# A change to a kernel

A Trainium2 kernel in raw Bass. Each change is traced through the code before it is run; then its result is given, and at the end why.

## The inputs

From the reference program:

~~~python
kernel_name = 'mk_perceiver_d1_seqx_r4_47a45c'
~~~

The reference program's inputs, by name, type and shape:

~~~text
x: float32 [16, 64, 256]
ctx_1024: float32 [16, 256, 256]
L0_xattn_Wq: float32 [256, 256]
L0_xattn_bq: float32 [256]
L0_xattn_Wk: float32 [256, 256]
L0_xattn_bk: float32 [256]
L0_xattn_Wv: float32 [256, 256]
L0_xattn_bv: float32 [256]
L0_xattn_Wo: float32 [256, 256]
L0_xattn_bo: float32 [256]
L0_attn_W_qkv: float32 [768, 256]
L0_attn_b_qkv: float32 [768]
L0_attn_W_lat: float32 [16, 16]
L0_attn_b_lat: float32 [16]
L0_attn_W_proj: float32 [256, 256]
L0_attn_b_proj: float32 [256]
L0_ffn_router_w: float32 [256, 8]
L0_ffn_router_b: float32 [8]
L0_ffn_expert_up: float32 [8, 1024, 256]
L0_ffn_expert_down: float32 [8, 256, 1024]
~~~

## The kernel

This version passes the check below. Parts that the changes do not touch are left out, as marked.

~~~python
from contextlib import ExitStack
import numpy as np
import concourse.bass as bass
from concourse import mybir
F32 = mybir.dt.float32
BF16 = mybir.dt.bfloat16
U32 = mybir.dt.uint32
ALU = mybir.AluOpType
ACT = mybir.ActivationFunctionType
AX_X = mybir.AxisListType.X
P = 128
B, L, D = 16, 64, 256
LC = 256
H = 16
HD = D // H
T = B * L // P
BT = P // L
KC = D // P
G = 4
NJ = KC * G
E, DFF = 8, 1024
FC = DFF // P
EPS = 1e-5
SCALE = HD ** -0.5
MASKED = -1e30
EVALS = 5
ND = 5
ROWS = {0: 8, T - 1: 7}
COMMON = 5
def thirds(a, b):
    n = b - a
    ends = [a, a + (n + 2) // 3, a + (n + 2) // 3 + (n + 1) // 3, b]
    return list(zip(ends, ends[1:]))
def dve_rows(t):
    return thirds(0, ROWS.get(t, COMMON))
def act_rows(t):
    return [(5, 8), (8, 12), (12, 16)] if ROWS.get(t, COMMON) == 5 else thirds(ROWS[t], BT * NJ)
MAX_BLOCKS = 2 * B * L // P + E - 1
NEWTON = 24
OFF_BY = 1e-3
C3 = 2.0
ORDER = {
    "PE": """
        B:warm_turn2 C:turn2 F:v1+ B:flag C:attend2 B:again0 F:stats B:tau B:weights0 F:norm B:again1 B:weights1 F:queries B:attend
        C:proj B:out F:keys B:norm2 C:router B:qkv F:scores0 F:scores1 B:latent B:warm_windows B:windows F:scores2 F:warm_scores3 C:logits F:scores3
        F:v0""",
    "ACT": """
        C:turn2 F:stats C:attend2 M:sums00 M:sums01 B:weights0 M:sums02 F:norm M:sums10 B:weights1 M:sums11 M:sums12
        B:attend M:sums20 M:sums21 M:sums22 B:norm2 F:keys M:sums30 C:router B:qkv F:scores0 B:latent F:scores1
        M:sums31 M:sums32 F:scores2 F:scores3 B:exp2 M:sums40 M:sums41 M:sums42""",
    "DVE": """
        B:tau F:stats M:sums00 F:norm B:weights0 M:sums01 M:sums02 M:update0 B:weights1 F:queries M:sums10 M:sums11
        M:sums12 M:update1 M:sums20 C:proj B:out M:sums21 B:norm2 C:norm3 M:sums22 M:update2 B:qkv M:sums30 M:sums31
        M:sums32 B:latent F:start0 B:windows M:update3 C:logits M:sums40 B:sum2 F:start1 M:sums41 M:sums42 F:v0
        M:update4 M:general F:v1""",
    "POOL": """
        F:stats C:proj B:out C:router C:logits F:xb F:start0 B:windows B:sum2 F:start1""",
}
ORDER = {engine: [tuple(x.split(":")) for x in text.split()] for engine, text in ORDER.items()}
LAG = {"F": 0, "M": 1, "B": 2, "C": 3}
DRAIN = {
    "PE": """
        C:turn2:5 F:v1:7 C:attend2:5 B:flag:6 B:again0:6 B:tau:6 B:weights0:6 R:rank:0 B:again1:6 B:weights1:6 C:proj:5
        B:attend:6 B:out:6 C:router:5 B:norm2:6 B:qkv:6 E:turn:0 C:logits:5 B:latent:6 E:turn:1 E:up0:0 E:up1:0
        B:windows:6 E:up2:0 E:up3:0 B:flag:7 E:down0:0 E:down1:0 E:down2:0 E:turn:2 B:again0:7 B:tau:7 E:down3:0
        B:weights0:7 E:up0:1 E:up1:1 C:turn2:6 E:up2:1 B:again1:7 E:up3:1 B:weights1:7 E:down0:1 C:attend2:6
        B:attend:7 C:proj:6 B:out:7 E:down1:1 E:down2:1 E:down3:1 B:norm2:7 C:router:6 E:up0:2 B:qkv:7 E:up1:2
        C:logits:6 B:latent:7 E:up2:2 E:up3:2 B:windows:7 E:down0:2 E:down1:2 E:down2:2 E:turn:3 E:down3:2 E:up0:3
        E:up1:3 E:up2:3 E:up3:3 E:down0:3 E:down1:3 C:turn2:7 R:rank:1 E:down2:3 E:down3:3 E:turn:4 C:attend2:7
        E:up0:4 E:up1:4 E:up2:4 E:up3:4 C:proj:7 E:down0:4 E:down1:4 E:turn:5 E:down2:4 E:down3:4 E:turn:6 E:up0:5
        C:router:7 E:up1:5 C:logits:7 E:up2:5 E:up3:5 E:down0:5 E:down1:5 E:up0:6 E:up1:6 R:rank:2 E:down2:5 E:down3:5
        E:up2:6 E:up3:6 E:down0:6 E:down1:6 E:turn:7 E:down2:6 E:up0:7 E:down3:6 E:up1:7 E:up2:7 E:up3:7 E:down0:7
        E:down1:7 E:down2:7 E:down3:7""",
    "ACT": """
        C:turn2:5 C:attend2:5 M:sums00:7 M:sums01:7 R:exp:0 B:weights0:6 M:sums02:7 M:sums10:7 M:sums11:7 M:sums12:7
        B:weights1:6 M:sums20:7 M:sums21:7 M:sums22:7 B:attend:6 M:sums30:7 M:sums31:7 M:sums32:7 B:norm2:6 C:router:5
        M:sums40:7 B:qkv:6 M:sums41:7 M:sums42:7 B:latent:6 E:gelu0:0 E:gelu1:0 B:exp2:6 B:weights0:7 C:turn2:6
        E:gelu0:1 E:gelu1:1 B:weights1:7 E:load:2 C:attend2:6 B:attend:7 B:norm2:7 C:router:6 E:load:3 B:qkv:7
        B:latent:7 E:load:4 E:load:5 E:gelu0:2 E:gelu1:2 R:exp:1 B:exp2:7 E:gelu0:3 E:load:6 E:gelu1:3 C:turn2:7
        C:attend2:7 E:gelu0:4 E:gelu1:4 C:router:7 E:load:7 E:gelu0:5 R:exp:2 E:gelu1:5 E:gelu0:6 E:gelu1:6 E:gelu0:7
        E:gelu1:7""",
    "DVE": """
        M:sums00:7 B:tau:6 R:greatest:0 M:sums01:7 M:sums02:7 R:choose:0 M:update0:7 B:weights0:6 M:sums10:7 R:place:0
        M:sums11:7 M:sums12:7 M:update1:7 B:weights1:6 C:proj:5 M:sums20:7 M:sums21:7 M:sums22:7 M:update2:7
        M:sums30:7 M:sums31:7 B:out:6 C:norm3:5 M:sums32:7 B:norm2:6 M:update3:7 M:sums40:7 B:qkv:6 E:tokens:0
        M:sums41:7 M:sums42:7 E:turned:0 B:latent:6 E:turned:1 C:logits:5 M:update4:7 M:general:7 B:windows:6 B:tau:7
        B:sum2:6 E:gate:0 E:turned:2 B:weights0:7 B:weights1:7 C:proj:6 B:out:7 C:norm3:6 B:norm2:7 E:gate:1 B:qkv:7
        C:logits:6 R:greatest:1 B:latent:7 B:windows:7 E:turned:3 E:gate:2 B:sum2:7 R:choose:1 R:place:1 E:turned:4
        E:gate:3 C:proj:7 E:turned:5 C:norm3:7 E:gate:4 E:turned:6 C:logits:7 R:greatest:2 R:choose:2 R:place:2
        E:gate:5 E:turned:7 E:gate:6 R:blocks:2 E:gate:7""",
    "POOL": """
        R:send0:0 R:send1:0 R:send2:0 R:send3:0 R:send4:0 C:proj:5 B:out:6 C:router:5 B:windows:6 B:sum2:6 E:add:0
        C:proj:6 B:out:7 C:router:6 E:add:1 B:windows:7 B:sum2:7 E:add:2 E:add:3 C:proj:7 R:send0:1 R:send1:1 E:add:4
        C:router:7 R:send0:2 E:add:5 E:add:6 E:add:7""",
}
BANKS = {
    "norm": {"xnT": 0}, "queries": {"q": 1}, "keys": {"k0": 2, "k1": 3}, "v0": {"v0": 2}, "v1": {"v1": 1},
    "scores0": {"s0": 0, "s1": 1}, "scores1": {"s2": 2, "s3": 3}, "scores2": {"s4": 0, "s5": 1},
    "scores3": {"s6": 2, "s7": 3}, "weights0": {"t0": 4, "t1": 5, "t2": 6, "t3": 7},
    "weights1": {"t4": 4, "t5": 5, "t6": 6, "t7": 7}, "attend": {"av": 4}, "out": {"wo": 5},
    "norm2": {"x2T": 6}, "qkv": {"qk": 7, "v": 4}, "latent": {"kl": 5, "vl": 6},
    "windows": {"l0": 7, "l1": 4, "l2": 5, "l3": 6}, "turn2": {"u0": 4, "u1": 5, "u2": 6, "u3": 7},
    "attend2": {"av2": 6}, "proj": {"pr": 6}, "router": {"x3T": 5}, "logits": {"rt": 4},
    "flag": {"fl": 3}, "tau": {"uT": 3},
    "rank": {"rk": 1}, "turn": {"et": 1}, "up0": {"eh0": 0}, "up2": {"eh1": 1}, "down0": {"ed": 2},
}
def lag(stage, step):
    return LAG[stage] + step.count("+")
def plan(engine):
    whole = [(stage, step.strip("+"), p - lag(stage, step)) for p in range(T) for stage, step in ORDER[engine] if p >= lag(stage, step)]
    return whole + [(stage, step, int(t)) for stage, step, t in (x.split(":") for x in DRAIN[engine].split())]
PLAN = {engine: plan(engine) for engine in ORDER}
FILLS = {bank: [(name, t) for _, step, t in PLAN["PE"] for name, at in BANKS.get(step, {}).items() if at == bank] for bank in range(8)}
WHERE = {fill: (bank, k) for bank, fills in FILLS.items() for k, fill in enumerate(fills)}
BANK = {name: at for step in BANKS.values() for name, at in step.items()}
def fills_till(name, t):
    return WHERE[name, t][1] + 1
WARM = {"warm_scores3": ("s7", 1), "warm_turn2": ("fl", 3), "warm_windows": ("l0", 1)}
STARTS = 4
LEVELS = [4] + [7] * (EVALS - 2) + [5]
READY = [2] + [5] * (EVALS - 1)
def level(it, k):
    return sum(LEVELS[:it]) + k + 1
PER = {"update_step": sum(LEVELS), "start_step": 2 * STARTS, "stats": 2,
       "sum_act": 3 * EVALS, "sum_dve": 3 * EVALS, "off_step": 3}
ZEROED = 5
PARTS = [(0, 5), (5, T - 1), (T - 1, T)]
EARLY = 8
CAP = T + 1
ROW = D + 1 + E
KEPT_LAG = 5
A0, A1, A2 = -0.0272, 1.527, 1.368
G0, G1 = 0.00693, 0.4176
def program(nc, a, out):
    with ExitStack() as ctx:
        def sb(name, shape, dt=F32):
            return ctx.enter_context(nc.sbuf_tensor(name, shape, dt))
        sems = {}
        def sem(name):
            if name not in sems:
                sems[name] = ctx.enter_context(nc.semaphore(name))
            return sems[name]
        def due(name, t, k=1):
            return sem(name), PER.get(name, 1) * t + k
        bank = [ctx.enter_context(nc.psum_tensor(f"bank{i}", [P, 512], F32)) for i in range(8)]
        def ps(name):
            return bank[BANK[name]]
        def full(name, t):
            return sem(f"bank{BANK[name]}_full"), fills_till(name, t)
        def filled(name):
            return sem(f"bank{BANK[name]}_full"), 1
        def emptied(name):
            return sem(f"bank{BANK[name]}_free"), 1
        def read_out(name, t):
            return sem(f"bank{BANK[name]}_free"), fills_till(name, t)
        def wait_free(pe, name, t):
            before = fills_till(name, t) - 1
            if before:
                pe.wait_ge(sem(f"bank{BANK[name]}_free"), before)
# ... lines 160 to 177 left out
        ident = sb("ident", [P, P])
# ... lines 179 to 212 left out
        flag = sb("flag", [P, 1], U32)
# ... lines 214 to 234 left out
        logits = sb("logits", [P, T, E])
# ... lines 236 to 263 left out
        lists = nc.dram_tensor("lists", (E * CAP * P, ROW), F32).ap()
# ... lines 265 to 270 left out
        def w_d(name):
            return a[name].rearrange("(c p) n -> p c n", p=P)
# ... lines 273 to 282 left out
        def whole(x):
            return x[tuple(slice(None) for _ in x.shape)]
        def sp_front(sp, n, i):
            t = 2 * n + i
            if not (isinstance(n, int) and n == 0):
                sp.wait_ge(*due("xb", t - 2))
                sp.wait_ge(*due("xn1", t - 2))
                sp.wait_ge(*full("k1", t - 2))
                sp.wait_ge(*full("v0", t - 2))
                sp.wait_ge(*full("v1", t - 2))
            sp.dma_start(xin[i][:, :], x_d[bass.ds(t, 1), :, :].rearrange("t p d -> p (t d)")).then_inc(sem(f"x_in{i}"), 16)
            sp.dma_start(ctxT[i][:, :, :], c_d[:, :, bass.ds(t * (BT * LC), BT * LC)]).then_inc(sem(f"ctx_in{i}"), 16)
        def sp_keep(sp, t):
            sp.wait_ge(*read_out("pr", t))
            sp.dma_start(out_d[t, :, :], x2[:, :]).then_inc(sem("x_kept"), 16)
        def ln_stats(dve, n, x, t):
            dve.bn_stats(out=ln[n]["st"][:, :], in_=x).then_inc(sem(f"ln{n}_stats"), 1)
            dve.wait_ge(*due(f"ln{n}_stats", t))
            parted(dve)
            dve.bn_aggr(out=ln[n]["mv"][:, :], in_=ln[n]["st"][:, :]).then_inc(sem(f"ln{n}_mean"), 1)
        def ln_rstd(pool, n, t):
            pool.wait_ge(*due(f"ln{n}_mean", t))
            parted(pool)
            pool.tensor_scalar(ln[n]["ve"][:, :], ln[n]["mv"][:, 1:2], EPS, 1.0, ALU.add, ALU.mult).then_inc(sem(f"ln{n}_var"), 1)
            pool.wait_ge(*due(f"ln{n}_var", t))
            pool.tensor_tensor(ln[n]["rstd"][:, :], ln[n]["ve"][:, :], nhalf[:, :], op=ALU.pow).then_inc(sem(f"ln{n}_rstd"), 1)
        def ln_apply(dve, n, y, x, t, done):
            dve.wait_ge(*due(f"ln{n}_rstd", t))
            dve.tensor_scalar(y, x, ln[n]["mv"][:, 0:1], ln[n]["rstd"][:, :], ALU.subtract, ALU.mult).then_inc(sem(done), 1)
        def after_first(t):
            return not (isinstance(t, int) and t == 0)
        mm = nc.tensor.matmul
        def transposed(dst, src):
            for c in range(KC):
                last = nc.tensor.transpose(dst[:, c * P:(c + 1) * P], src[:, c * P:(c + 1) * P], ident[:, :])
            return last
        def times(dst, xT, w, width=D):
            for c in range(KC):
                last = mm(dst[:, 0:width], xT[:, c, :], w[:, c, :], start=(c == 0), stop=(c == KC - 1))
            return last
        def parted(eng):
            eng.sem_inc(sem(f"parted_{eng.engine.name}"), 1)
        def pe_front(pe, step, t, n, i):
            if step == "norm":
                if t == 0:
                    pe.wait_ge(sem("w_ident"), 16)
                pe.wait_ge(*due("xn1", t))
                wait_free(pe, "xnT", t)
                transposed(ps("xnT"), xn1).then_inc(*filled("xnT"))
            if step == "queries":
                if t == 0:
                    pe.wait_ge(sem("w_q"), 16)
                pe.wait_ge(*read_out("xnT", t))
                wait_free(pe, "q", t)
                for c in range(KC):
# ... lines 338 to 377 left out
        def pe_back(pe, step, t, i):
            if step == "flag":
                pe.wait_ge(*due("off_step", t, 3))
                wait_free(pe, "fl", t)
                mm(ps("fl")[:, 0:1], ones[:, :], far[:, :], start=True, stop=True).then_inc(*filled("fl"))
            if step in ("again0", "again1"):
                b = int(step[-1])
# ... lines 385 to 392 left out
            if step == "tau":
                pe.wait_ge(*due("tau", t))
                wait_free(pe, "uT", t)
                nc.tensor.transpose(ps("uT")[:, 0:P], u_out[:, :, :].rearrange("p g n -> p (g n)"), ident[:, :]).then_inc(*filled("uT"))
            if step in ("weights0", "weights1"):
# ... lines 398 to 402 left out
                for c in range(KC):
                    for g in range(G):
# ... lines 405 to 407 left out
                        if c == KC - 1:
                            last.then_inc(*filled(f"t{b * G + g}"))
            if step == "attend":
                for m in range(G, 2 * G):
                    pe.wait_ge(*read_out(f"t{m}", t))
# ... lines 413 to 423 left out
            if step == "out":
                pe.wait_ge(*read_out("av", t))
                wait_free(pe, "wo", t)
                times(ps("wo"), oT, wo).then_inc(*filled("wo"))
            if step == "norm2":
                pe.wait_ge(*due("xn2", t))
                wait_free(pe, "x2T", t)
                transposed(ps("x2T"), xn2).then_inc(*filled("x2T"))
            if step == "qkv":
                pe.wait_ge(*read_out("x2T", t))
                for f, first, count in (("qk", 0, 2 * KC), ("v", 2 * KC, KC)):
# ... lines 435 to 439 left out
                    last.then_inc(*filled(f))
            if step == "latent":
                pe.wait_ge(*read_out("qk", t))
                wait_free(pe, "kl", t)
# ... lines 444 to 451 left out
                last.then_inc(*filled("vl"))
            if step == "windows":
                pe.wait_ge(*read_out("qk", t))
                pe.wait_ge(*read_out("kl", t))
                for g in range(G):
                    wait_free(pe, f"l{g}", t)
                for m in range(BT * KC):
                    b, c = divmod(m, KC)
                    for g in range(G):
                        last = mm(ps(f"l{g}")[:, m * L:(m + 1) * L],
                                  q2[32 * g:32 * g + 32, c, b, :, :].rearrange("p h q -> p (h q)"),
                                  klT[32 * g:32 * g + 32, c, b * L:(b + 1) * L], start=True, stop=True)
                        if m == BT * KC - 1:
                            last.then_inc(*filled(f"l{g}"))
            if step == "turn2":
                pe.wait_ge(*due("weights2", t))
                parted(pe)
                for g in range(G):
                    wait_free(pe, f"u{g}", t)
                    parted(pe)
                    for n in range(BT * KC):
                        last = nc.tensor.transpose(ps(f"u{g}")[0:L, n * P:(n + 1) * P], a2[:, g, n, :], ident[:, :])
                    last.then_inc(*filled(f"u{g}"))
            if step == "attend2":
                pe.wait_ge(*read_out("vl", t))
                parted(pe)
                for g in range(G):
                    pe.wait_ge(*read_out(f"u{g}", t))
                parted(pe)
                wait_free(pe, "av2", t)
                parted(pe)
                for b in range(BT):
                    for c in range(KC):
                        for g in range(G):
                            for par in range(2):
                                last = mm(ps("av2")[32 * g:32 * g + 32, c * P + b * L:c * P + (b + 1) * L],
                                          vz2[:, b, par, c * P + 32 * g:c * P + 32 * g + 32],
                                          a2T[:, g, b * KC + c, par * L:(par + 1) * L],
                                          start=(par == 0), stop=(par == 1))
                last.then_inc(*filled("av2"))
            if step == "proj":
                pe.wait_ge(*read_out("av2", t))
                wait_free(pe, "pr", t)
                times(ps("pr"), o2T, wproj).then_inc(*filled("pr"))
            if step == "router":
                pe.wait_ge(*due("xn3", t))
                wait_free(pe, "x3T", t)
                transposed(ps("x3T"), xn3).then_inc(*filled("x3T"))
            if step == "logits":
                pe.wait_ge(*read_out("x3T", t))
                wait_free(pe, "rt", t)
                times(ps("rt"), xn3T, wr, E).then_inc(*filled("rt"))
        def flat(x):
            return x.rearrange("p a b -> p (a b)")
        def flat3(x):
            return x.rearrange("p a b c -> p (a b c)")
        def act_front(act, step, t, n, i):
            if step == "norm":
                act.wait_ge(*full("xnT", t))
                if after_first(t):
                    act.wait_ge(*full("q", t - 1))
                act.activation(flat(xn1T[:, :, :]), ps("xnT")[:, 0:D], ACT.Copy).then_inc(*emptied("xnT"))
            if step == "keys":
                if t == 0:
                    act.wait_ge(sem("w_bq"), 32)
                for c in range(KC):
                    act.wait_ge(*full(f"k{c}", t))
                    if c == 0 and not (isinstance(n, int) and n == 0):
                        act.wait_ge(*full("t7", t - 2))
                    act.activation(kT[i][:, c, :], ps(f"k{c}")[:, :], ACT.Identity, bias=bqk[:, KC + c:KC + c + 1]).then_inc(*emptied(f"k{c}"))
# ... lines 522 to 526 left out
        def act_back(act, step, t, i):
            if step in ("weights0", "weights1"):
                for m in range(G * int(step[-1]), G * int(step[-1]) + G, 2):
                    act.wait_ge(*full(f"t{m}", t))
                    if m == 0 and after_first(t):
                        act.wait_ge(*full("av", t - 1))
                    act.activation(flat3(aT[:, m, :, :, :]), ps(f"t{m}")[:, :], ACT.Relu).then_inc(*emptied(f"t{m}"))
            if step == "attend":
                act.wait_ge(*full("av", t))
                if after_first(t):
                    act.wait_ge(*full("wo", t - 1))
                act.activation(flat(oT[:, :, :]), ps("av")[:, 0:D], ACT.Copy).then_inc(*emptied("av"))
            if step == "norm2":
                act.wait_ge(*full("x2T", t))
                if after_first(t):
                    act.wait_ge(*full("v", t - 1))
                act.activation(flat(xn2T[:, :, :]), ps("x2T")[:, 0:D], ACT.Copy).then_inc(*emptied("x2T"))
            if step == "qkv":
                act.wait_ge(*full("v", t))
                if after_first(t):
                    act.wait_ge(*full("vl", t - 1))
                for c in range(KC):
                    last = act.activation(v2T[:, c, :], ps("v")[:, c * P:(c + 1) * P], ACT.Identity,
                                          bias=bqkv[:, 2 * KC + c:2 * KC + c + 1])
                last.then_inc(*emptied("v"))
            if step == "latent":
                act.wait_ge(*full("kl", t))
                if after_first(t):
                    for g in range(G):
                        act.wait_ge(*full(f"l{g}", t - 1))
# ... lines 557 to 560 left out
            if step == "turn2":
                for g in range(G):
                    act.wait_ge(*full(f"u{g}", t))
                    if g == 0 and after_first(t):
                        act.wait_ge(*full("av2", t - 1))
                    act.activation(flat(a2T[:, g, :, :]), ps(f"u{g}")[0:L, :], ACT.Copy).then_inc(*emptied(f"u{g}"))
            if step == "attend2":
                act.wait_ge(*full("av2", t))
                if after_first(t):
                    act.wait_ge(*full("pr", t - 1))
                act.activation(flat(o2T[:, :, :]), ps("av2")[:, 0:D], ACT.Copy).then_inc(*emptied("av2"))
            if step == "router":
                act.wait_ge(*full("x3T", t))
                if after_first(t):
                    act.wait_ge(*full("rt", t - 1))
                act.activation(flat(xn3T[:, :, :]), ps("x3T")[:, 0:D], ACT.Copy).then_inc(*emptied("x3T"))
        def act_evals(act, it, half, t, i):
            if it == 0:
# ... lines 579 to 590 left out
        def masked_bias(dve, dst, bias, name):
            for par in range(2):
                last = dve.tensor_scalar(dst[:, par, :].rearrange("p (c b) -> p c b", c=KC), bias.unsqueeze(2).to_broadcast([P, KC, BT]), parity[:, par:par + 1], 1.0, ALU.mult, ALU.mult)
            last.then_inc(sem(name), 1)
            dve.wait_ge(sem(name), 1)
        def masked_queries(dve, dst, name, bias):
            for par in range(2):
                last = dve.scalar_tensor_tensor(out=dst[:, :, :, par, :].rearrange("p c b q -> p (c b) q"), in0=ps(name)[:, 0:KC * P].rearrange("p (n q) -> p n q", n=KC * BT),
                                                scalar=parity[:, par:par + 1],
                                                in1=bias[:, par, :].unsqueeze(2).to_broadcast([P, KC * BT, L]),
                                                op0=ALU.mult, op1=ALU.add)
            return last
        def heads_of(x, par):
            return x.rearrange("p (h two d) -> p h two d", two=2, d=HD)[:, :, par, :]
        def dve_front(dve, step, t, n, i):
# ... lines 606 to 610 left out
            if step == "norm":
                if after_first(t):
                    dve.wait_ge(*full("xnT", t - 1))
                ln_apply(dve, 0, xn1[:, 0:D], xin[i][:, :], t, "xn1")
            if step == "queries":
# ... lines 616 to 636 left out
        def dve_back(dve, step, t, n, i):
            if step == "tau":
                dve_general_run(dve, t, i)
                dve.sem_inc(sem("tau"), 1)
# ... lines 641 to 687 left out
            if step == "proj":
                dve.wait_ge(*full("pr", t))
                dve.wait_ge(*due("x1b", t))
                if after_first(t):
                    dve.wait_ge(sem("x_kept"), 16 * t)
                dve.tensor_tensor(x2[:, :], ps("pr")[:, 0:D], x1b[:, :], op=ALU.add).then_inc(*emptied("pr"))
                dve.wait_ge(*read_out("pr", t))
                ln_stats(dve, 2, x2[:, :], t)
            if step == "norm3":
                if after_first(t):
                    dve.wait_ge(*full("x3T", t - 1))
                    dve.wait_ge(*due("x3_kept", t - 1))
                ln_apply(dve, 2, xn3[:, :], x2[:, :], t, "xn3")
            if step == "logits":
                dve.wait_ge(*full("rt", t))
                dve.tensor_tensor(logits[:, bass.ds(t, 1), :].rearrange("p t e -> p (t e)"), ps("rt")[:, 0:E], brr[:, :], op=ALU.add).then_inc(*emptied("rt"))
        def dve_stats(dve, b, t, i):
            for g in range(G):
                dve.wait_ge(*read_out(f"s{b * G + g}", t))
            for j in range(NJ):
                last = dve.bn_stats(out=st[i][:, b, j, :], in_=s_sb[i][:, b, j, :])
            last.then_inc(sem("stats"), 1)
        def dve_evals(dve, it, half, t, i):
            if it == 0:
# ... lines 712 to 724 left out
        def by_group(x):
            return x.rearrange("p (b g c) -> p b g c", b=BT, c=KC)
        def dve_update(dve, it, t):
            def rows(x):
                return x.rearrange("p b j -> p (b j)")
            def link(k, ins):
                ins.then_inc(sem("update_step"), 1)
                dve.wait_ge(*due("update_step", t, level(it, k)))
# ... lines 733 to 761 left out
        def dve_general(dve, t, i):
            dve.wait_ge(*due("update_step", t, level(EVALS - 1, LEVELS[-1] - 1)))
            dve.tensor_scalar(off16[:, :], f_it[:, EVALS - 1, :, :].rearrange("p b j -> p (b j)"), 1.0, 1.0, ALU.subtract, ALU.mult).then_inc(sem("off_step"), 1)
            dve.wait_ge(*due("off_step", t, 1))
            dve.tensor_reduce(off[:, :], off16[:, :], axis=AX_X, op=ALU.max, apply_absolute_value=True).then_inc(sem("off_step"), 1)
            dve.wait_ge(*due("off_step", t, 2))
            dve.tensor_scalar(far[:, :], off[:, :], OFF_BY, 1.0, ALU.is_gt, ALU.mult).then_inc(sem("off_step"), 1)
        def dve_general_run(dve, t, i):
            dve.wait_ge(*full("fl", t))
            dve.tensor_copy(flag[:, :], ps("fl")[:, 0:1]).then_inc(*emptied("fl"))
            dve.wait_ge(*read_out("fl", t))
            parted(dve)
            rows_far = dve.value_load(flag[0:1, 0:1], min_val=0, max_val=P)
# ... lines 775 to 803 left out
        def pool_start(pool, b, t, i):
            def link(k, ins):
                ins.then_inc(sem("start_step"), 1)
                pool.wait_ge(*due("start_step", t, STARTS * b + k))
                parted(pool)
            mean2, squares, root, curved, center, near, far = [guess[:, b, m, :] for m in range(7)]
            halves = st[i][:, b, :, :]
            pool.wait_ge(*due("stats", t, b + 1))
            pool.tensor_tensor(mean2, halves[:, :, 1], halves[:, :, 4], op=ALU.add)
            link(1, pool.tensor_tensor(squares, halves[:, :, 2], halves[:, :, 5], op=ALU.add))
# ... lines 814 to 820 left out
        def pool_front(pool, step, t, n, i):
            if step == "stats":
                ln_rstd(pool, 0, t)
            if step in ("start0", "start1"):
                pool_start(pool, int(step[-1]), t, i)
            if step == "xb":
# ... lines 827 to 832 left out
                pool.wait_ge(sem(f"x_in{i}"), n * 16 + 16)
                if not (isinstance(n, int) and n == 0):
                    pool.wait_ge(*read_out("wo", t - 2))
                pool.tensor_tensor(xb[i][:, :], xin[i][:, :], bor[:, :], op=ALU.add).then_inc(sem("xb"), 1)
        def pool_back(pool, step, t, n, i):
            if step == "out":
                ln_rstd(pool, 1, t)
                if after_first(t):
                    pool.wait_ge(*read_out("pr", t - 1))
                pool.tensor_tensor(x1b[:, :], x1[:, :], bpr[:, :], op=ALU.add).then_inc(sem("x1b"), 1)
            if step == "windows":
                pool.wait_ge(*due("max2", t))
                pool.tensor_tensor(e2[:, :, :, :].rearrange("p g n k -> p (g n) k"), a2[:, :, :, :].rearrange("p g n k -> p (g n) k"),
                                   mx2[:, :, :].rearrange("p g n -> p (g n)").unsqueeze(2).to_broadcast([P, G * BT * KC, L]),
                                   op=ALU.subtract).then_inc(sem("shifted2"), 1)
            if step == "sum2":
                pool.wait_ge(*due("rsum2", t))
                pool.tensor_tensor(a2[:, :, :, :].rearrange("p g n k -> p (g n) k"), e2[:, :, :, :].rearrange("p g n k -> p (g n) k"),
                                   rs2[:, :, :].rearrange("p g n -> p (g n)").unsqueeze(2).to_broadcast([P, G * BT * KC, L]),
                                   op=ALU.mult).then_inc(sem("weights2"), 1)
            if step == "proj":
                ln_rstd(pool, 2, t)
            if step == "router":
                pool.wait_ge(*due("xn3", t))
                pool.tensor_copy(x3_all[:, t, 0:D], xn3[:, :]).then_inc(sem("x3_kept"), 1)
        def pe_warm(pe, step, t):
            name, times_over = WARM[step]
            wait_free(pe, name, t)
            for _ in range(times_over):
                mm(ps(name)[:, :], ident[:, :], flat(wk[:, :, :]), start=True, stop=True)
        def pe_step(pe, stage, step, t):
            if step in WARM:
                return pe_warm(pe, step, t)
            if stage == "F":
                pe_front(pe, step, t, *divmod(t, 2))
            if stage in "BC":
                pe_back(pe, step, t, t % 2)
            if stage == "R":
                pe_route(pe, step, t)
            if stage == "E":
                pe_early(pe, step, t)
        def act_step(act, stage, step, t):
            if stage == "F":
                act_front(act, step, t, *divmod(t, 2))
            if stage == "M":
                act_evals(act, int(step[4]), int(step[5]), t, t % 2)
            if stage in "BC":
                act_back(act, step, t, t % 2)
            if stage == "R":
                act_route(act, step, t)
            if stage == "E":
                act_early(act, step, t)
        def dve_step(dve, stage, step, t):
            if stage == "F":
                dve_front(dve, step, t, *divmod(t, 2))
            if stage == "M":
                if step.startswith("sums"):
                    dve_evals(dve, int(step[4]), int(step[5]), t, t % 2)
                elif step.startswith("update"):
                    dve_update(dve, int(step[6]), t)
                else:
                    dve_general(dve, t, t % 2)
            if stage in "BC":
# ... lines 896 to 900 left out
        def pool_step(pool, stage, step, t):
            if stage == "F":
                pool_front(pool, step, t, *divmod(t, 2))
            if stage in "BC":
                pool_back(pool, step, t, *divmod(t, 2))
            if stage == "R":
                pool_route(pool, step, t)
            if stage == "E":
                pool_early(pool, step, t)
        def passes(eng, engine, one_step, before_back=None):
            back = False
            for stage, step, t in PLAN[engine]:
                if stage == "B" and not back:
                    back = True
                    eng.wait_ge(sem("w_back"), 16 * len(loads_back))
                    if before_back:
                        before_back(eng)
                one_step(eng, stage, step, t)
        route_steps = [0]
        def link(dve, ins):
            ins.then_inc(sem("route_step"), 1)
            route_steps[0] += 1
            dve.wait_ge(sem("route_step"), route_steps[0])
        def tiled(x):
            return x.rearrange("p (t e) -> p t e", e=E)
        def act_route(act, step, part):
            t0, t1 = PARTS[part]
            act.wait_ge(sem("logits_shifted"), part + 1)
            act.activation(flat(ex3[:, t0:t1, :]), flat(rt_a[:, t0:t1, :]), ACT.Exp).then_inc(sem("router_exp"), 1)
        def dve_route(dve, step, part):
            if step == "greatest":
                dve_greatest(dve, part)
            if step == "choose":
                dve_choose(dve, part)
            if step == "place":
                dve_place(dve, part)
            if step == "blocks":
                dve_blocks(dve)
        def dve_greatest(dve, part):
            t0, t1 = PARTS[part]
            dve.wait_ge(*read_out("rt", t1 - 1))
            link(dve, dve.tensor_reduce(rt_r[:, 0, t0:t1], logits[:, t0:t1, :], axis=AX_X, op=ALU.max))
            dve.tensor_tensor(rt_a[:, t0:t1, :], logits[:, t0:t1, :], rt_r[:, 0, t0:t1].unsqueeze(2).to_broadcast([P, t1 - t0, E]),
                              op=ALU.subtract).then_inc(sem("logits_shifted"), 1)
        def dve_choose(dve, part):
            t0, t1 = PARTS[part]
            def per_tile(k):
                return rt_r[:, k, t0:t1]
            def spread(k):
                return rt_r[:, k, t0:t1].unsqueeze(2).to_broadcast([P, t1 - t0, E])
            def of(x):
                return x[:, t0:t1, :]
# ... lines 953 to 993 left out
        def dve_blocks(dve):
            link(dve, dve.tensor_tensor(count[:, 4, :], held[:, 1, :], count[:, 7, :], op=ALU.add))
            link(dve, dve.tensor_tensor(count[:, 0, :], count[:, 4, :], floor[:, :], op=ALU.subtract))
            link(dve, dve.tensor_tensor(over[:, :, :], count[:, 0, :].unsqueeze(2).to_broadcast([P, E, T - 1]),
                                        steps[:, :].unsqueeze(1).to_broadcast([P, E, T - 1]), op=ALU.is_gt))
            link(dve, dve.tensor_reduce(count[:, 1, :], over[:, :, :], axis=AX_X, op=ALU.add))
            link(dve, dve.tensor_scalar(count[:, 2, :], count[:, 1, :], 1.0, 1.0, ALU.add, ALU.mult))
            link(dve, dve.tensor_tensor(summed[:, :, :], count[:, 2, :].unsqueeze(1).to_broadcast([P, E, E]), before8[:, :, :], op=ALU.mult))
            link(dve, dve.tensor_reduce(count[:, 3, :], summed[:, :, :], axis=AX_X, op=ALU.add))
            dve.tensor_copy(blocks[:, 0:E], count[:, 2, :]).then_inc(sem("blocks"), 1)
            dve.tensor_copy(blocks[:, E:2 * E], count[:, 3, :]).then_inc(sem("blocks"), 1)
        SEEDS = {"result_ready": 1, "turned": 1, "meta": 1, "token": 1, "meta_next": 1}
        SETS = 5
        LATE = [3, 4, 5, 6, 7, 0, 1, 2]
        FIRST = [0, 1, 0, 1, 2, 3, 4, 0]
        HOME = FIRST[:]
        HOME[0], HOME[1], HOME[2] = FIRST[3], FIRST[4], FIRST[5]
        def pair(x):
            return x[:, 0:KC * DFF].rearrange("p (c f) -> p c f", c=KC), x[:, KC * DFF:].rearrange("p (f d) -> p f d", f=FC)
# ... lines 1013 to 1017 left out
        def expert_loop(eng, each_block, at_expert=None):
            eng.wait_ge(sem("blocks"), 2)
            for e in LATE:
                if at_expert:
                    at_expert(eng, e)
                n = eng.value_load(blocks[0:1, e:e + 1], min_val=1, max_val=T)
                first = eng.value_load(blocks[0:1, E + e:E + e + 1], min_val=0, max_val=MAX_BLOCKS - 1)
                with eng.Fori(0, n) as j:
                    each_block(eng, first + j, e, j + (e * CAP + (1 if e < EARLY else 0)))
        def pe_turn():
            return transposed(bank[3], xe)
        def weights_in(e):
            return sem(f"w_exp{e}"), 32
        def pe_expert_weights(pe, e):
            pe.wait_ge(sem(f"w_late{e}"), 32) if e < 3 else pe.wait_ge(*weights_in(e))
            parted(pe)
        def pe_block(pe, g, e, _):
# ... lines 1035 to 1049 left out
        def act_block(act, g, e, at):
            for h in range(2):
                act.wait_ge(sem("up"), g * 2 + (h + 1))
                act.activation(flat(hT[:, 4 * h:4 * h + 4, :]), bank[h][:, :], ACT.Gelu).then_inc(sem("hidden"), 1)
        def act_expert_weights(act, e):
            if e in (4, 5, 6):
                before = act.value_load(blocks[0:1, E + e:E + e + 1], min_val=1, max_val=MAX_BLOCKS - 1)
                act.wait_ge(sem("down"), before)
                parted(act)
                expert_up(act, e - 4, HOME[e - 4], f"w_late{e - 4}")
                expert_down(act, e - 4, HOME[e - 4], f"w_late{e - 4}")
        def dve_turned(dve, g):
            dve.wait_ge(sem("turned"), g + (1 + SEEDS["turned"]))
            dve.tensor_copy(flat(xeT[:, :, :]), bank[3][:, 0:D]).then_inc(sem("rows_turned"), 1)
            dve.wait_ge(sem("rows_in"), g * 16 + 16)
            dve.wait_ge(sem("meta"), g + SEEDS["meta"])
            dve.tensor_copy(meta_next[:, :], xe[:, D:ROW]).then_inc(sem("meta_next"), 1)
        def dve_block(dve, g, e, _):
            dve.wait_ge(sem("result_ready"), g + SEEDS["result_ready"])
            dve.wait_ge(sem("meta_next"), g + 1 + SEEDS["meta_next"])
            dve.wait_ge(sem("token"), g + SEEDS["token"])
            dve.tensor_copy(meta[:, :], meta_next[:, :]).then_inc(sem("meta"), 1)
            dve_turned(dve, g + 1)
            dve.wait_ge(sem("meta"), g + 1 + SEEDS["meta"])
            dve.wait_ge(sem("result_added"), g * 16 + 16 * (EARLY + 1))
            dve.tensor_copy(token[:, :], meta[:, 0:1]).then_inc(sem("token"), 1)
            dve.wait_ge(sem("down"), g + 1)
            dve.tensor_scalar(ye[:, :], bank[2][:, 0:D], meta[:, 1 + e:2 + e], 1.0, ALU.mult, ALU.mult).then_inc(sem("result_ready"), 1)
        def pool_block(pool, g, e, _):
            pool.wait_ge(sem("token"), g + (1 + SEEDS["token"]))
            pool.wait_ge(sem("result_ready"), g + (1 + SEEDS["result_ready"]))
            parted(pool)
            pool.indirect_dma_start(out=out, out_offset=bass.IndirectOffsetOnAxis(ap=token[:, 0:1], axis=0),
                                    in_=ye[:, :], in_offset=None, compute_op=ALU.add).then_inc(sem("result_added"), 16)
        def sp_block(sp, g, e, at):
            sp.wait_ge(sem("turned"), g + SEEDS["turned"])
            sp.wait_ge(sem("meta_next"), g + SEEDS["meta_next"])
            parted(sp)
            sp.dma_start(xe[:, :], lists_d[bass.ds(at, 1), :, :].rearrange("t p d -> p (t d)")).then_inc(sem("rows_in"), 16)
        def blocks_till(eng):
            e = LATE[-1]
            return eng.value_load(blocks[0:1, e:e + 1], min_val=1, max_val=T) + \
                eng.value_load(blocks[0:1, E + e:E + e + 1], min_val=0, max_val=MAX_BLOCKS - 1)
        def expert_up(eng, e, at=None, name=None):
            eng.dma_start(up_of[FIRST[e] if at is None else at][:, :, :], up_d[:, :, e, :]).then_inc(sem(name or f"w_exp{e}"), 16)
        def expert_down(eng, e, at=None, name=None):
            eng.dma_start(down_of[FIRST[e] if at is None else at][:, :, :], dn_d[:, :, e, :]).then_inc(sem(name or f"w_exp{e}"), 16)
        def pool_first_experts(pool):
            parted(pool)
            expert_up(pool, 0)
            expert_down(pool, 0)
            expert_up(pool, 1)
            expert_down(pool, 1)
            pool.wait_ge(sem("zeros"), 1)
            pool.dma_start(out_d[T, :, :], zeros).then_inc(sem("result_added"), 16)
            pool.tensor_copy(x3_all[:, :, D], ids[:, :]).then_inc(sem("ids_kept"), 1)
# ... lines 1106 to 1118 left out
        def pe_route(pe, step, part):
            t0, t1 = PARTS[part]
            pe.wait_ge(sem("selected"), part + 1)
            wait_free(pe, "rk", part)
            for s in range(t1 - t0):
                mm(ps("rk")[:, s * E:(t1 - t0) * E], ones[:, :] if s else earlier[:, :], selected[:, t0 * E:(t1 - s) * E],
                   start=(s == 0), stop=(s == t1 - t0 - 1))
            mm(ps("rk")[:, T * E:T * E + (t1 - t0) * E], ones[:, :], selected[:, t0 * E:t1 * E], start=True, stop=True)\
                .then_inc(*filled("rk"))
        def pool_route(pool, step, part):
            t = PARTS[part][0] + int(step[4:])
            if step == "send0":
                pool.wait_ge(sem("lists_zeroed"), 16)
                pool.wait_ge(sem("ids_kept"), 1)
                pool.wait_ge(sem("gates"), part + 1)
                pool.wait_ge(sem("slots"), 2 * part + 2)
            pool.wait_ge(*due("x3_kept", t))
            for k in range(2):
                pool.indirect_dma_start(out=lists, out_offset=bass.IndirectOffsetOnAxis(ap=list_slot[:, k, t:t + 1], axis=0),
                                        in_=x3_all[:, t, :], in_offset=None).then_inc(sem("scattered" if part else "scattered_early"), 16)
        early = s_sb[0][:, :, :, :].rearrange("p b j k -> p (b j k)")
        rows8 = early[:, 0:EARLY * ROW].rearrange("p (e r) -> p e r", e=EARLY)
# ... lines 1141 to 1143 left out
        def sp_early_rows(sp):
            sp.wait_ge(*due("tau", T - 2))
            sp.wait_ge(sem("scattered_early"), 16 * 2 * PARTS[0][1])
            sp.dma_start(rows8, lists.rearrange("(e n p) r -> n p e r", n=CAP, p=P)[0, :, 0:EARLY, :]).then_inc(sem("early_rows"), 16)
# ... lines 1148 to 1175 left out
        def act_early(act, step, e):
            if step.startswith("gelu"):
# ... lines 1178 to 1181 left out
                if e == 0 and h == 0:
                    act.wait_ge(*due("tau", T - 2))
                act.activation(flat(hT[:, 4 * h:4 * h + 4, :]), ps(f"eh{h}")[:, :], ACT.Gelu).then_inc(*emptied(f"eh{h}"))
            if step == "load":
                if FIRST[e] in FIRST[:e]:
                    act.wait_ge(*full("ed", max(k for k in range(e) if FIRST[k] == FIRST[e])))
                elif FIRST[e] == 2:
                    act.wait_ge(*due("tau", T - 1))
                else:
                    act.wait_ge(*full("av", T - 1))
# ... lines 1192 to 1207 left out
        def pool_early(pool, step, e):
            if e == 0:
                pool.wait_ge(sem("x_kept"), 16 * PARTS[0][1])
                pool.wait_ge(sem("tokens"), 1)
            pool.wait_ge(*read_out("ed", e))
            pool.indirect_dma_start(out=out, out_offset=bass.IndirectOffsetOnAxis(ap=token8[:, e:e + 1], axis=0),
                                    in_=ye8, in_offset=None, compute_op=ALU.add).then_inc(sem("result_added"), 16)
        def pool_blocks(pool):
            pool.wait_ge(sem("x_kept"), 16 * T)
            expert_loop(pool, pool_block)
# ... lines 1218 to 1240 left out
        def _(pe):
            passes(pe, "PE", pe_step)
            for i in range(4):
                pe.wait_ge(sem(f"bank{i}_free"), len(FILLS[i]))
            pe.wait_ge(sem("blocks"), 2)
            pe.wait_ge(sem("rows_in"), 16)
            pe_turn().then_inc(sem("turned"), 1)
            expert_loop(pe, pe_block, at_expert=pe_expert_weights)
        @block.scalar
        def _(act):
            for dst, src, name in loads_act:
                act.dma_start(whole(dst), src).then_inc(sem(name), 16)
            passes(act, "ACT", act_step)
            expert_loop(act, act_block, at_expert=act_expert_weights)
        @block.vector
        def _(dve):
            dve.memset(zeros, 0.0).then_inc(sem("zeros"), 1)
            dve.wait_ge(sem("zeros"), 1)
            passes(dve, "DVE", dve_step)
            for name, seed in SEEDS.items():
                dve.sem_inc(sem(name), seed)
            dve_turned(dve, 0)
            expert_loop(dve, dve_block)
        @block.gpsimd
        def _(pool):
            for dst, value in ((nhalf, -0.5), (phalf, 0.5)):
                pool.memset(whole(dst), value).then_inc(sem("halves"), 1)
            pool.wait_ge(sem("halves"), 2)
            passes(pool, "POOL", pool_step, before_back=pool_first_experts)
            pool_blocks(pool)
INPUTS = ["x", "ctxT", "wq", "wk", "wv", "wo", "wqkv", "wproj", "wlat", "wr", "bqk", "bqkv", "blatk",
          "bv", "bo", "blatv", "bproj", "br", "ident", "pick", "parity", "wbias", "order8", "earlier", "steps", "before8", "home", "blank", "floor", "ids", "upT", "downT"]
def layouts(i):
    def c(x):
        return np.ascontiguousarray(x)
    def column(b):
        return c(b.reshape(-1, P).T)
    def rows(b):
        return c(np.broadcast_to(b.reshape(1, -1), (P, b.size)))
# ... lines 1280 to 1297 left out
    return {
# ... lines 1299 to 1303 left out
        "blatk": c(np.tile(i["L0_attn_b_lat"], heads).reshape(P, 1)),
        "bv": rows(i["L0_xattn_bv"]), "bo": rows(i["L0_xattn_bo"]), "blatv": rows(np.tile(i["L0_attn_b_lat"], H)),
        "bproj": rows(i["L0_attn_b_proj"]), "br": rows(i["L0_ffn_router_b"]),
        "ident": np.eye(P, dtype=np.float32), "pick": pick, "parity": parity, "wbias": c(np.tile(wbias, (2, 1))),
        "order8": np.tile(np.arange(E, 0, -1, dtype=np.float32), (P, 1)),
        "earlier": np.triu(np.ones((P, P), np.float32), 1),
        "steps": np.tile(P * np.arange(1, T, dtype=np.float32), (P, 1)),
        "floor": np.tile(np.where(np.arange(E) < EARLY, P, 0).astype(np.float32), (P, 1)),
        "home": np.tile(P * CAP * np.arange(E, dtype=np.float32), (P, 1)),
# ... lines 1313 to 1317 left out
def kernel(**inputs):
    import concourse.bacc as bacc
    from concourse.bass_utils import run_bass_kernel_spmd
    arrays = layouts({k: np.asarray(v) for k, v in inputs.items()})
    nc = bacc.Bacc("TRN2", target_bir_lowering=False, num_devices=1)
    aps = {n: nc.dram_tensor(f"in_{n}", arrays[n].shape, F32, kind="ExternalInput").ap() for n in INPUTS}
    out = nc.dram_tensor("out", ((T + 1) * P, D), F32, kind="ExternalOutput").ap()
    program(nc, aps, out)
    got = run_bass_kernel_spmd(nc, [{f"in_{n}": arrays[n] for n in INPUTS}], core_ids=[0])
    return got.results[0]["out"][0:B * L].reshape(B, L, D)
~~~

## The check

Each version is built for the chip and then run in the instruction-level simulator with its race detector on. The run must end, and the outputs must be finite and agree with the reference within bounds. A version can fail by a data race, a semaphore race, a deadlock, NaN or inf, wrong values, a read of memory that it has not written, or a refusal by the build. The simulator fills memory that was never written with NaN and refuses most reads of bytes that still belong to an earlier tile.

## Change 1, to the kernel above

~~~diff
--- before.py
+++ after.py
@@ -41,7 +41,7 @@
 C3 = 2.0
 ORDER = {
     "PE": """
-        B:warm_turn2 C:turn2 F:v1+ B:flag C:attend2 B:again0 F:stats B:tau B:weights0 F:norm B:again1 B:weights1 F:queries B:attend
+        B:warm_turn2 C:turn2 F:v1+ C:attend2a B:flag C:attend2b B:again0 F:stats B:tau B:weights0 F:warm_norm F:norm B:again1 B:weights1 F:queries B:attend
         C:proj B:out F:keys B:norm2 C:router B:qkv F:scores0 F:scores1 B:latent B:warm_windows B:windows F:scores2 F:warm_scores3 C:logits F:scores3
         F:v0""",
     "ACT": """
@@ -60,13 +60,13 @@
 LAG = {"F": 0, "M": 1, "B": 2, "C": 3}
 DRAIN = {
     "PE": """
-        C:turn2:5 F:v1:7 C:attend2:5 B:flag:6 B:again0:6 B:tau:6 B:weights0:6 R:rank:0 B:again1:6 B:weights1:6 C:proj:5
-        B:attend:6 B:out:6 C:router:5 B:norm2:6 B:qkv:6 E:turn:0 C:logits:5 B:latent:6 E:turn:1 E:up0:0 E:up1:0
-        B:windows:6 E:up2:0 E:up3:0 B:flag:7 E:down0:0 E:down1:0 E:down2:0 E:turn:2 B:again0:7 B:tau:7 E:down3:0
-        B:weights0:7 E:up0:1 E:up1:1 C:turn2:6 E:up2:1 B:again1:7 E:up3:1 B:weights1:7 E:down0:1 C:attend2:6
-        B:attend:7 C:proj:6 B:out:7 E:down1:1 E:down2:1 E:down3:1 B:norm2:7 C:router:6 E:up0:2 B:qkv:7 E:up1:2
-        C:logits:6 B:latent:7 E:up2:2 E:up3:2 B:windows:7 E:down0:2 E:down1:2 E:down2:2 E:turn:3 E:down3:2 E:up0:3
-        E:up1:3 E:up2:3 E:up3:3 E:down0:3 E:down1:3 C:turn2:7 R:rank:1 E:down2:3 E:down3:3 E:turn:4 C:attend2:7
+        C:turn2:5 F:v1:7 C:attend2a:5 C:attend2b:5 B:flag:6 B:again0:6 B:tau:6 B:weights0:6 R:rank:0 B:again1:6
+        B:weights1:6 C:proj:5 B:attend:6 B:out:6 C:router:5 B:norm2:6 B:qkv:6 E:turn:0 C:logits:5 B:latent:6 E:turn:1
+        E:up0:0 E:up1:0 B:windows:6 E:up2:0 E:up3:0 B:flag:7 E:down0:0 E:down1:0 E:down2:0 E:turn:2 B:again0:7 B:tau:7
+        E:down3:0 B:weights0:7 E:up0:1 E:up1:1 C:turn2:6 E:up2:1 B:again1:7 E:up3:1 B:weights1:7 E:down0:1 C:attend2a:6
+        C:attend2b:6 B:attend:7 C:proj:6 B:out:7 E:down1:1 E:down2:1 E:down3:1 B:norm2:7 C:router:6 E:up0:2 B:qkv:7 E:up1:2
+        C:logits:6 B:latent:7 E:up2:2 E:up3:2 B:windows:7 E:down0:2 E:down1:2 E:down2:2 E:turn:3 E:down3:2 E:up0:3 E:up1:3
+        E:up2:3 E:up3:3 E:down0:3 E:down1:3 C:turn2:7 R:rank:1 E:down2:3 E:down3:3 E:turn:4 C:attend2a:7 C:attend2b:7
         E:up0:4 E:up1:4 E:up2:4 E:up3:4 C:proj:7 E:down0:4 E:down1:4 E:turn:5 E:down2:4 E:down3:4 E:turn:6 E:up0:5
         C:router:7 E:up1:5 C:logits:7 E:up2:5 E:up3:5 E:down0:5 E:down1:5 E:up0:6 E:up1:6 R:rank:2 E:down2:5 E:down3:5
         E:up2:6 E:up3:6 E:down0:6 E:down1:6 E:turn:7 E:down2:6 E:up0:7 E:down3:6 E:up1:7 E:up2:7 E:up3:7 E:down0:7
@@ -100,7 +100,7 @@
     "weights1": {"t4": 4, "t5": 5, "t6": 6, "t7": 7}, "attend": {"av": 4}, "out": {"wo": 5},
     "norm2": {"x2T": 6}, "qkv": {"qk": 7, "v": 4}, "latent": {"kl": 5, "vl": 6},
     "windows": {"l0": 7, "l1": 4, "l2": 5, "l3": 6}, "turn2": {"u0": 4, "u1": 5, "u2": 6, "u3": 7},
-    "attend2": {"av2": 6}, "proj": {"pr": 6}, "router": {"x3T": 5}, "logits": {"rt": 4},
+    "attend2a": {"av2": 6}, "proj": {"pr": 6}, "router": {"x3T": 5}, "logits": {"rt": 4},
     "flag": {"fl": 3}, "tau": {"uT": 3},
     "rank": {"rk": 1}, "turn": {"et": 1}, "up0": {"eh0": 0}, "up2": {"eh1": 1}, "down0": {"ed": 2},
 }
@@ -115,7 +115,7 @@
 BANK = {name: at for step in BANKS.values() for name, at in step.items()}
 def fills_till(name, t):
     return WHERE[name, t][1] + 1
-WARM = {"warm_scores3": ("s7", 1), "warm_turn2": ("fl", 3), "warm_windows": ("l0", 1)}
+WARM = {"warm_scores3": ("s7", 1), "warm_turn2": ("fl", 3), "warm_windows": ("l0", 1), "warm_norm": ("xnT", 1)}
 STARTS = 4
 LEVELS = [4] + [7] * (EVALS - 2) + [5]
 READY = [2] + [5] * (EVALS - 1)
@@ -472,7 +472,7 @@
                     for n in range(BT * KC):
                         last = nc.tensor.transpose(ps(f"u{g}")[0:L, n * P:(n + 1) * P], a2[:, g, n, :], ident[:, :])
                     last.then_inc(*filled(f"u{g}"))
-            if step == "attend2":
+            if step == "attend2a":
                 pe.wait_ge(*read_out("vl", t))
                 parted(pe)
                 for g in range(G):
@@ -480,7 +480,8 @@
                 parted(pe)
                 wait_free(pe, "av2", t)
                 parted(pe)
-                for b in range(BT):
+            if step in ("attend2a", "attend2b"):
+                for b in range(BT // 2) if step == "attend2a" else range(BT // 2, BT):
                     for c in range(KC):
                         for g in range(G):
                             for par in range(2):
@@ -488,6 +489,7 @@
                                           vz2[:, b, par, c * P + 32 * g:c * P + 32 * g + 32],
                                           a2T[:, g, b * KC + c, par * L:(par + 1) * L],
                                           start=(par == 0), stop=(par == 1))
+            if step == "attend2b":
                 last.then_inc(*filled("av2"))
             if step == "proj":
                 pe.wait_ge(*read_out("av2", t))
@@ -857,6 +859,8 @@
                 pool.tensor_copy(x3_all[:, t, 0:D], xn3[:, :]).then_inc(sem("x3_kept"), 1)
         def pe_warm(pe, step, t):
             name, times_over = WARM[step]
+            if step == "warm_norm" and not after_first(t):
+                return
             wait_free(pe, name, t)
             for _ in range(times_over):
                 mm(ps(name)[:, :], ident[:, :], flat(wk[:, :, :]), start=True, stop=True)
~~~

### Trace

1. The hunks, in order.
   - `ORDER["PE"]`: `B:flag C:attend2` becomes `C:attend2a B:flag C:attend2b`, and `F:warm_norm` enters before `F:norm`. Banks 6, 3 and 0 are involved.
   - `DRAIN["PE"]`: each `C:attend2:t` (t = 5, 6, 7) becomes an a/b pair, and the lines are rewrapped.
   - `BANKS`: the key of `av2` (bank 6) becomes `attend2a`.
   - `WARM`: gains `warm_norm` on `xnT` (bank 0), one matmul.
   - `pe_back`: the waits stay under `attend2a`, the loop over `b` is split, and the `filled("av2")` increment moves under `attend2b`.
   - `pe_warm`: returns early for `warm_norm` at t = 0.

2. Are the plan and its tokens still sound? `plan` splits on ":" and takes `LAG["C"]` = 3 for both halves, so at p = 3 both run with t = 0, at p = 5 with t = 2, and at p = 7 with t = 4. The drain then supplies 5, 6 and 7. Read token by token, the rewrapped drain has the old sequence: turn2:5, v1:7, a:5, b:5, flag:6, again0:6, and on to down0:1, a:6, b:6, attend:7, then down3:3, turn:4, a:7, b:7, up0:4. No token is lost or doubled. The eight tiles each get one a and one b.

3. Do the fill counts hold? `FILLS` adds `av2` once per tile because only `attend2a` is a key of `BANKS`; `attend2b` and `warm_norm` give `{}`. A double fill would have made `full("av2", t)` unreachable. The increment comes once per tile, from `attend2b`, and only the `fl` fill of bank 3 can lie between the halves. Bank 6 therefore keeps its sequence x2T, l3, u2, av2, pr and t6, as the plan orders them per pass, and its numbers match the increments. ACT's plan still says `C:attend2`, and `act_back` tests `step == "attend2"` with `full("av2", t)`, which looks up by tile name, so it still resolves.

4. Are both halves computed? `BT` = 128 // 64 = 2 and `BT // 2` = 1. The `for b in A if cond else B:` header is a conditional expression: `range(1)` gives b = 0 for a, and `range(1, 2)` gives b = 1 for b. Each half runs 2 (c) × 4 (g) × 2 (par) = 16 matmuls. `last` is bound in the call for `attend2b` before `last.then_inc`. Columns are `c*P + b*L`: 0:64 and 128:192 in the first half, 64:128 and 192:256 in the second, so all 256 columns that ACT reads are written.

5. Does the break in the middle of bank 6 harm accumulation? The PSUM page of the Trainium skill says a first matmul clears bits over the bank and the quadrants written, not data. Each pair par = 0, 1 opens and closes before the next, and the split falls after par = 1. The intervening `mm(ps("fl")[:, 0:1], ...)` clears bits in bank 3 only. The b = 1 pairs open with their own `start`. The data of b = 0 stay.

6. Can ACT read bank 6 before b = 1 lands? `act.wait_ge(*full("av2", t))` needs the increment attached to the final matmul. The tensor engine page says MATMULs start and complete in program order, so this increment covers both halves. There is no bank conflict, since nothing else is admitted to bank 6 until that increment and ACT's `emptied("av2")`.

7. Are the operands stable across the flag wait? `a2T` is rewritten by ACT in turn2 of the next tile after `act.wait_ge(*full("av2", t - 1))`, again the end of `attend2b`. The writer of `vz2` is in lines left out of `dve_back`; a wait on the `av2` fill there would now be met only after both halves, no earlier than before. Nothing printed lets a writer pass on `attend2a` alone.

8. Can moving `attend2a` ahead of `flag` close a cycle? At pass p, flag waits `due("off_step", p-2, 3)`, produced by DVE's `M:general` in pass p-1. What now stands before flag is `read_out("vl", p-3)`, `read_out("u0..u3", p-3)` and bank 6's free count.
   - The steps that handle vl are `B:latent` at pass p-1, before DVE's `B:tau` of pass p, which waits `full("fl", p-2)`. The reader's line itself is left out.
   - The reads of u come from ACT's `C:turn2`, first in its pass p, after `full("u", p-3)` and `full("av2", p-4)`; PE's turn2 of this pass and `attend2b` of the previous pass supply those.
   - PE's turn2 needs `weights2` of p-3, from POOL's sum2 in pass p-1.
   - ACT's remaining work of pass p-1 ends in sums42 of p-2, which depends on DVE work before its `general`, hence before any use of flag p-2.
   
   So `attend2a` has no path back to this flag. `attend2b` sits after flag, where the whole step was. In the drain, both halves precede flag:6; flag:7 precedes a:6 as before.

9. Is bank 3 disturbed? `warm_turn2` writes junk to it, then `flag` waits free and overwrites column 0 with `start=True`. Turn2, v1 and attend2a touch banks 4 to 7, 1 and 6. Nothing else fills bank 3 between, so the `fl` number is unchanged.

10. Does `warm_norm` race on bank 0? It executes `wait_free(pe, "xnT", t)`, then writes `ps("xnT")[:, :]`, 512 fp32 columns, exactly one 2 KiB bank. For t = 1, bank 0's earlier fills are xnT, s0 and s4 of tile 0, so it waits `bank0_free` >= 3. For t = 4 it waits 12, and for t = 7 it waits 21. The reader of s4 has then finished. Norm previously took this wait after `xn1`; is that order needed? `xn1` guards the transpose source, which the warm matmul does not read. The next bank 0 free can arise only from xnT(t), which PE has not filled, so no other increment can meet the wait. The early eh0 fills begin in the drain, after p = 7.

11. Is anyone misled by the junk? The warm matmul has no increment. The following `transposed` rewrites columns 0:256, and ACT reads only `[:, 0:D]` after `bank0_full`. PE writes land in issue order by the PSUM page. Columns 256:512 of bank 0 are filled next by s0 under its own fill. Bits set by the warm matmul do no harm, since the transposes that follow clear the bank's bits and overwrite.

12. Are its inputs written and legal? `ident[:, :]` is [128,128] and `flat(wk)` is 128 × 512, the form already issued by `pe_warm` for s7. At t = 0, `after_first(0)` is False and the step returns, before the load of `wk` has been waited for. From t = 1, `F:keys` and `warm_scores3` of tile 0 have passed on the same queue; the wait for `wk` is in left-out lines of `pe_front`, but the keys product must precede them. Could expert weights overwrite `wk` before p = 7's warm step? That overlay, if any, must already spare `warm_scores3` at p = 7, which comes later on PE and reads the same bytes.

13. Could the warm step deadlock? It waits for s4 of t-1 at the place where norm would wait anyway; only `due("xn1", t)` changes order with it, and no PE instruction other than the warm matmul lies between. DVE's norm needs `full("xnT", t - 1)`, long given. Nothing new is held back.

14. Weighing: no fault was found. The riskiest new access is the full-bank warm write to bank 0, closed by `wait_free(pe, name, t)` and the early return at t = 0. Next is the reordering of `attend2a` before flag, closed by ACT's and POOL's producers lying ahead of DVE's `tau`. Left-out lines of `pe_back` and `dve_back` leave a small remainder. The forecast is that this version passes.

Verdict before the run: it passes the check (chance of passing: 91 in 100).

### Result

The version passed the check. It also gave the right result on a Trainium2 chip.

## Why change 1 passed

A near version failed with a data race:

~~~text
RaceCondition: Single-core race (core 0)
READ(ident) without proper synchronization with prior op WRITE(ident) that updates w_ident to 16, but this READ only waited on w_ident >= 0. The prior op is SDMA packets on HWDGE queue of Activation (qActDynamicHW) engines 0,1,2,3,4,5,6,7,8,9,10,11,12,13,14,15 (#0 on engine 0).
Prior Instruction I-3999 : ACT DMACopy out=[dt.float32@ident_set:[[128, 128], [1, 128]]] in=[dt.float32@in_ident_set:[[128, 128], [1, 128]]] queue=qActDynamicHW mode=Copy oob_is_err=True cce_op=AluOpType.bypass single_packet=False ant_dge_precooked=True  update:S[w_ident]+=16
[cut]
~~~

From that version to this one:

~~~diff
--- before.py
+++ after.py
@@ -860,4 +860,6 @@
         def pe_warm(pe, step, t):
             name, times_over = WARM[step]
+            if step == "warm_norm" and not after_first(t):
+                return
             wait_free(pe, name, t)
             for _ in range(times_over):
~~~

The easiest place to break was the first trip of `F:warm_norm`. `ORDER["PE"]` puts it before `F:norm`, and `pe_front` takes `pe.wait_ge(sem("w_ident"), 16)` only inside `norm`, at `t == 0`. At t = 0 `wait_free` adds no wait either, because `xnT` is the first fill of bank 0. The line that keeps this right is `if step == "warm_norm" and not after_first(t): return`.

The near version differs only by that guard. Its message names a READ of `ident` that "only waited on w_ident >= 0" against the ACT-queue DMA I-3999, which updates `w_ident` to 16. The printed part of the message does not name the reader, but the guard acts only at t = 0, so the matching read is the `ident[:, :]` of the warm matmul on that trip. The rule is in the DMA page: data has landed only at the full count of 16.

From t = 1 the PE queue has already passed norm's wait at tile 0. The write to bank 0 waits for 3 reads at t = 1 and 21 at t = 7, so the reader of `s4` is done. `transposed` then rewrites columns 0:256, all that ACT copies. The split of `attend2` keeps one increment of `av2`, on the last matmul of `attend2b`, and the break falls between closed accumulation pairs.

The trace in hindsight. The forecast was right. Step 12 decided it: it found the early return at t = 0 and the load that has not been waited for. It named only the load of `wk`; the message names `ident`, and norm's `w_ident` wait at tile 0 covers later trips, which the step did not trace.
Step 3 is false in "x2T, l3, u2, av2, pr and t6": it omits t2, which `B:weights0` puts in bank 6, and vl, which `B:latent` puts there, and `B:weights1` precedes `C:proj`, so the order is u2, av2, t2, t6, pr, x2T, vl, l3. The conclusion stands, since no bank 6 fill lies between the halves.
Steps 7 and 12 rested on left-out lines for the writer of `vz2`, the wait for `wk` and any overlay on it. The pass shows no race there in the simulator, and the chip run gave the right result.

To carry over. When a warm-up matmul is placed ahead of a step that holds a once-only load wait at `t == 0`, check every operand of the warm-up, `ident` included, for a completed wait earlier on the same queue on the first trip.
